# A change to a kernel

A Trainium2 kernel in Tile for eight cores. Each change is traced through the code before it is run; then its result is given, and at the end why.

## The reference

~~~python
import numpy as np
import jax
import jax.numpy as jnp
def _softmax(x, axis=-1):
    return jax.nn.softmax(x, axis=axis)
def _gelu(x):
    return jax.nn.gelu(x, approximate=True)
def _silu(x):
    return jax.nn.silu(x)
def _sigmoid(x):
    return jax.nn.sigmoid(x)
def _layernorm(x, axis=-1, eps=1e-05):
    m = jnp.mean(x, axis=axis, keepdims=True)
    v = jnp.var(x, axis=axis, keepdims=True)
    return (x - m) / jnp.sqrt(v + eps)
def _scatter_add(tgt, idx, src, axis=0):
    return tgt.at[idx].add(src)
def _segment_sum(src, seg, n):
    return jax.ops.segment_sum(src, seg, n)
kernel_name = 'mk_flamingo_gated_d1_seqx_r4_c52141'
def setup_float32(seed: int=0):
    np.random.seed(seed)
    _w = jnp.asarray
    def _rec_inputs():
        import jax
        import jax.numpy as jnp
        _rk = jax.random.key(0)
        x = 7.22e-05 + 1 * jax.random.normal(jax.random.fold_in(_rk, 1), (8, 256, 512), jnp.float32)
        _lenS = 256 - jax.random.randint(jax.random.fold_in(_rk, 7), (8,), 0, max(1, 256 // 4) + 1, jnp.int32)
        _lenS2 = 256 - jax.random.randint(jax.random.fold_in(_rk, 8), (8,), 0, max(1, 256 // 4) + 1, jnp.int32)
        _ctx_512P = jax.random.normal(jax.random.fold_in(_rk, 11), (8, 16, 128), jnp.float32)
        _ctx_512c = jax.random.dirichlet(jax.random.fold_in(_rk, 511), 0.3 * jnp.ones((16,), jnp.float32), (8, 256))
        _ctx_512t = jnp.einsum('bsk,bkd->bsd', _ctx_512c, _ctx_512P)
        _ctx_512t = _ctx_512t * jax.lax.rsqrt(jnp.mean(jnp.square(_ctx_512t)) + 1e-12) * 0.953939
        ctx_512 = -0.000514642 + 1.00011 * (_ctx_512t + 0.3 * jax.random.normal(jax.random.fold_in(_rk, 611), (8, 256, 128), jnp.float32))
        _g = jax.random.normal(jax.random.fold_in(_rk, 9001), (2, 1), jnp.float32)
        _g = jnp.sign(_g) * jnp.maximum(jnp.abs(_g), 1.0) + (_g == 0) * 1.0
        g_xattn = _g[0]
        g_ffn = _g[1]
        return (x, ctx_512, g_xattn, g_ffn)
    x, ctx_512, g_xattn, g_ffn = _rec_inputs()
    def _L0_xattn_setup():
        import jax, jax.numpy as jnp
        import numpy as np
        import math
        NUM_Q_HEADS = 32
        NUM_KV_HEADS = 8
        key = jax.random.key(0)
        k1, k2, k3 = jax.random.split(key, 3)
        B, S, E = (2, 512, 512)
        kv_E = NUM_KV_HEADS * (E // NUM_Q_HEADS)
        q = jax.random.normal(k1, (B, S, E), dtype=jnp.float32)
        k = jax.random.normal(k2, (B, S, kv_E), dtype=jnp.float32)
        v = jax.random.normal(k3, (B, S, kv_E), dtype=jnp.float32)
        return {'q': q, 'k': k, 'v': v}
    _L0_xattn_all = _L0_xattn_setup()
    _L0_xattn_in = {k: v for k, v in _L0_xattn_all.items() if k in ()}
    del _L0_xattn_all
    def _L0_ffn_setup():
        import jax, jax.numpy as jnp
        import numpy as np
        HIDDEN = 512
        INTER = 1408
        B, S = (2, 512)
        def _ternary(key, shape):
            return jax.random.randint(key, shape, -1, 2).astype(jnp.float32)
        key = jax.random.key(0)
        ks = jax.random.split(key, 7)
        x = jax.random.normal(ks[0], (B, S, HIDDEN), dtype=jnp.float32)
        gate_w = _ternary(ks[1], (INTER, HIDDEN))
        up_w = _ternary(ks[2], (INTER, HIDDEN))
        down_w = _ternary(ks[3], (HIDDEN, INTER))
        gate_s = jax.random.uniform(ks[4], (INTER,), minval=0.01, maxval=0.1, dtype=jnp.float32)
        up_s = jax.random.uniform(ks[5], (INTER,), minval=0.01, maxval=0.1, dtype=jnp.float32)
        down_s = jax.random.uniform(ks[6], (HIDDEN,), minval=0.01, maxval=0.1, dtype=jnp.float32)
        return {'x': x, 'gate_w': gate_w, 'up_w': up_w, 'down_w': down_w, 'gate_s': gate_s, 'up_s': up_s, 'down_s': down_s}
    _L0_ffn_all = _L0_ffn_setup()
    _L0_ffn_in = {k: v for k, v in _L0_ffn_all.items() if k in ('gate_w', 'up_w', 'down_w', 'gate_s', 'up_s', 'down_s')}
    del _L0_ffn_all
    return {'x': x, 'ctx_512': ctx_512, 'g_xattn': g_xattn, 'g_ffn': g_ffn, 'L0_ffn_gate_w': _L0_ffn_in['gate_w'], 'L0_ffn_up_w': _L0_ffn_in['up_w'], 'L0_ffn_down_w': _L0_ffn_in['down_w'], 'L0_ffn_gate_s': _L0_ffn_in['gate_s'], 'L0_ffn_up_s': _L0_ffn_in['up_s'], 'L0_ffn_down_s': _L0_ffn_in['down_s']}
def reference_float32(x, ctx_512, g_xattn, g_ffn, L0_ffn_gate_w, L0_ffn_up_w, L0_ffn_down_w, L0_ffn_gate_s, L0_ffn_up_s, L0_ffn_down_s):
    import jax
    import jax.numpy as jnp
    def _L0_xattn_ref(q, k, v):
        import jax, jax.numpy as jnp
        import numpy as np
        import math
        NUM_Q_HEADS = 32
        NUM_KV_HEADS = 8
        B, S, E = q.shape
        H, KV = (NUM_Q_HEADS, NUM_KV_HEADS)
        D = E // H
        G = H // KV
        scale = math.sqrt(D)
        qh = q.reshape(B, S, KV, G, D).transpose(0, 2, 3, 1, 4)
        kh = k.reshape(B, S, KV, D).transpose(0, 2, 1, 3)
        vh = v.reshape(B, S, KV, D).transpose(0, 2, 1, 3)
        scores = jnp.einsum('bkgsd,bktd->bkgst', qh, kh) / scale
        weights = jax.nn.softmax(scores, axis=-1)
        out = jnp.einsum('bkgst,bktd->bkgsd', weights, vh)
        return out.transpose(0, 3, 1, 2, 4).reshape(B, S, E)
    def _L0_ffn_ref(x, gate_w, up_w, down_w, gate_s, up_s, down_s):
        import jax, jax.numpy as jnp
        import numpy as np
        HIDDEN = 512
        INTER = 1408
        B, S = (2, 512)
        def _ternary(key, shape):
            return jax.random.randint(key, shape, -1, 2).astype(jnp.float32)
        b, s, h = x.shape
        xf = x.reshape(b * s, h)
        g = jnp.einsum('th,ih->ti', xf, gate_w) * gate_s
        u = jnp.einsum('th,ih->ti', xf, up_w) * up_s
        hdn = jax.nn.silu(g) * u
        out = jnp.einsum('ti,hi->th', hdn, down_w) * down_s
        return out.reshape(b, s, -1)
    x = x + jnp.tanh(g_xattn[0]) * _L0_xattn_ref(_layernorm(x, axis=-1), ctx_512, ctx_512)
    x = x + jnp.tanh(g_ffn[0]) * _L0_ffn_ref(_layernorm(x, axis=-1), L0_ffn_gate_w, L0_ffn_up_w, L0_ffn_down_w, L0_ffn_gate_s, L0_ffn_up_s, L0_ffn_down_s)
    return x
_drawn_inputs = setup_float32
def setup_float32(seed=0):
    import zlib
    import numpy as np
    out = dict(_drawn_inputs(seed))
    spreads = {}
    factors = {}
    for name, (base, spread) in spreads.items():
        noise = np.random.default_rng([zlib.crc32(name.encode()), seed]).standard_normal(out[name].shape)
        drawn = base * np.exp(spread * noise) if base else spread * noise
        out[name] = jnp.asarray(drawn.astype(out[name].dtype))
    for name, factor in factors.items():
        out[name] = (out[name] * factor).astype(out[name].dtype)
    return out
def setup_inputs():
    return {k: jnp.asarray(v).astype(jnp.bfloat16) for k, v in setup_float32(0).items()}
def reference(**inputs):
    out = reference_float32(**{k: v.astype(jnp.float32) for k, v in inputs.items()})
    return jax.tree.map(lambda v: v.astype(jnp.bfloat16), out)
~~~

## The kernel

This version passes the check below.

~~~python
import concourse.bass as bass
from concourse import mybir
from concourse.libnrt import (
    PhysicalAddress,
    get_dma_mask_from_physical,
    logical_to_physical_core_id,
)
F32 = mybir.dt.float32
BF16 = mybir.dt.bfloat16
ALU = mybir.AluOpType
AF = mybir.ActivationFunctionType
ENG = mybir.EngineType
BRANCH = (ENG.PE, ENG.Activation, ENG.DVE, ENG.Pool, ENG.SP)
N_CORES = 8
GROUPS = [list(range(N_CORES))]
EPS = 1e-5
NT = 11
K_NORM2 = -1.0
def input_shard_spec():
    cores = ("core_a", "core_b", "hbm")
    return {
        "x": (cores, None, None),
        "ctx_512": (cores, None, None),
    }
def kernel(tc, ins, outs):
    nc = tc.nc
    x, ctx = ins["x"], ins["ctx_512"]
    gw, uw, dw = ins["L0_ffn_gate_w"], ins["L0_ffn_up_w"], ins["L0_ffn_down_w"]
    gs, us, ds = ins["L0_ffn_gate_s"], ins["L0_ffn_up_s"], ins["L0_ffn_down_s"]
    out = outs[0]
    with (
        tc.tile_pool(name="one", bufs=1) as one,
        tc.tile_pool(name="work", bufs=2) as work,
        tc.tile_pool(name="small", bufs=4) as small,
        tc.tile_pool(name="pp", bufs=3) as pp,
        tc.tile_pool(name="psc", bufs=2, space=bass.MemoryType.PSUM) as psc,
        tc.tile_pool(name="pgu", bufs=2, space=bass.MemoryType.PSUM) as pgu,
        tc.tile_pool(name="pm", bufs=2, space=bass.MemoryType.PSUM) as pm,
    ):
        x_sb = one.tile([128, 2, 512], BF16, name="x_sb")
        ctx_sb = one.tile([128, 2, 8, 16], BF16, name="ctx_sb")
        s_rows = one.tile([128, 128], BF16, name="s_rows")
        s_col = one.tile([128, 2 * NT], F32, name="s_col")
        ds_row = one.tile([128, 512], BF16, name="ds_row")
        ds_tg = one.tile([128, 512], BF16, name="ds_tg")
        g_t = one.tile([128, 4, NT * 128], BF16, name="g_t")
        u_t = one.tile([128, 4, NT * 128], BF16, name="u_t")
        d_t = one.tile([128, NT, 512], BF16, name="d_t")
        d_s = one.tile([128, NT, 512], BF16, name="d_s")
        g_in = one.tile([128, 2], BF16, name="g_in")
        tg_x = one.tile([128, 1], F32, name="tg_x")
        sq = one.tile([128, 16, 16], F32, name="sq")
        norm2 = one.tile([128, 16], F32, name="norm2")
        too_long = one.tile([128, 16], BF16, name="too_long")
        flag = one.tile([1, 1], mybir.dt.int32, name="flag")
        tg = one.tile([128, 2], F32, name="tg")
        ones = one.tile([128, 128], BF16, name="ones")
        ident = one.tile([128, 128], BF16, name="ident")
        eps = one.tile([128, 1], F32, name="eps")
        neg_half = one.tile([128, 1], F32, name="neg_half")
        v_aug = one.tile([128, 2, 8, 17], BF16, name="v_aug")
        knat = one.tile([128, 2, 4 * 272], BF16, name="knat")
        km = one.tile([128, 4, 2, 2, 128], BF16, name="km")
        recv = [
            one.tile([128, 8, n], BF16, name=f"recv{i}") for i, n in enumerate((512, 256, 256))
        ]
        class LayerNorm:
            def __init__(self, name, chunks):
                self.name, self.chunks = name, chunks
                self.st = small.tile([128, chunks, 6], F32, name=f"st_{name}", tag="st")
            def stats(self, i, src):
                nc.vector.bn_stats(self.st[:, i], src)
            def aggregate(self):
                self.mv = small.tile([128, 2], F32, name=f"mv_{self.name}", tag="mv")
                self.rs = small.tile([128, 1], F32, name=f"rs_{self.name}", tag="rs")
                nc.vector.bn_aggr(self.mv[:], self.st[:])
            def rstd(self):
                ve = small.tile([128, 1], F32, name=f"ve_{self.name}", tag="ve")
                nc.vector.tensor_scalar(ve[:], self.mv[:, 1:2], EPS, None, ALU.add)
                nc.gpsimd.tensor_tensor(self.rs[:], ve[:], neg_half[:], ALU.pow)
            def rstd_act(self):
                ln = small.tile([128, 1], F32, name=f"ln_{self.name}", tag="ve")
                nc.scalar.activation(ln[:], self.mv[:, 1:2], AF.Ln, bias=eps[:])
                nc.scalar.activation(self.rs[:], ln[:], AF.Exp, scale=-0.5)
            def apply(self, dst, src):
                nc.vector.tensor_scalar(
                    dst, src, self.mv[:, 0:1], self.rs[:, 0:1], ALU.subtract, ALU.mult
                )
        qt = {}
        def bank(shape, dtype, name):
            whole = pm.tile([128, 512 if dtype == F32 else 1024], dtype, name=name, tag="m")
            n = 1
            for d in shape[1:]:
                n *= d
            flat = whole[0 : shape[0], 0:n]
            if len(shape) == 2:
                return flat
            dims = "abcd"[: len(shape) - 1]
            sizes = {d: e for d, e in zip(dims[1:], shape[2:])}
            return flat.rearrange(f"p ({' '.join(dims)}) -> p {' '.join(dims)}", **sizes)
        def keys_transpose(j0, j1):
            ps = bank([128, j1 - j0, 2, 2, 128], BF16, f"kps{j0}")
            for j in range(j0, j1):
                for h in range(2):
                    for t in range(2):
                        lo = 128 * (2 * j + h)
                        nc.tensor.transpose(
                            ps[:, j - j0, h, t], knat[:, t, lo : lo + 128], ident[:]
                        )
            return ps
        sc_of, p_of, pv_of, x1_of, ln_of = {}, {}, {}, {}, {}
        def unit(i):
            return i // 8, (i % 8) // 2, i % 2
        PARTS = (slice(0, 1), slice(1, 2), slice(2, 4))
        def first_unit():
            p_of[0] = pp.tile([128, 2, 4, 128], BF16, name="p0", tag="p")
            whole = psc.tile([128, 2, 4, 128], F32, name="sc0", tag="sc")
            for n, g in enumerate(PARTS):
                m = g.stop - g.start
                if n:
                    sc = pgu.tile([128, 2, m, 128], F32, name=f"sc0{n}", tag="gu")[:]
                else:
                    sc = whole[:, :, 0:1]
                for h in range(2):
                    rows = slice(0, 128) if n else slice(64 * h, 64 * (h + 1))
                    nc.tensor.matmul(
                        sc[:, h], lhsT=km[rows, 0, h, 0], rhs=qt[0][rows, g],
                        start=True, stop=True,
                    )
                nc.scalar.activation(p_of[0][:, :, g], sc, AF.Exp, scale=0.25)
        def scores(i):
            s, j, t = unit(i)
            sc_of[i] = psc.tile([128, 2, 4, 128], F32, name=f"sc{i}", tag="sc")
            for h in range(2):
                rows = slice(64 * h, 64 * (h + 1)) if i == 9 or i >= 11 else slice(0, 128)
                nc.tensor.matmul(
                    sc_of[i][:, h], lhsT=km[rows, j, h, t], rhs=qt[s][rows], start=True, stop=True
                )
        def exponent(i):
            p_of[i] = pp.tile([128, 2, 4, 128], BF16, name=f"p{i}", tag="p")
            nc.scalar.activation(p_of[i][:], sc_of[i][:], AF.Exp, scale=0.25)
        def values(i):
            s, j, t = unit(i)
            if t == 0:
                pv_of[s, j] = bank([128, 8, 17], F32, f"pv{s}{j}")
            for h in range(2):
                for g in range(4):
                    nc.tensor.matmul(
                        pv_of[s, j][:, 4 * h + g], lhsT=p_of[i][:, h, g],
                        rhs=v_aug[:, t, j + 4 * h], start=t == 0 and h == 0 and g == 0,
                        stop=t == 1, skip_group_check=True,
                    )
        def pair(t, j):
            return t.rearrange("p (h j e) -> p h j e", h=2, j=4)[:, :, j]
        def finalize(s, j):
            pv = pv_of[s, j]
            if j == 0:
                x1_of[s] = one.tile([128, 512], BF16, name=f"x1_{s}")
                ln_of[s] = LayerNorm(f"f{s}", 4)
            rec = small.tile([128, 8, 1], F32, name=f"rec{s}{j}", tag="rec")
            nc.vector.reciprocal(rec[:], pv[:, :, 16:17])
            at = work.tile([128, 8, 16], BF16, name=f"at{s}{j}", tag="at")
            nc.vector.scalar_tensor_tensor(
                at[:], pv[:, :, 0:16], tg_x[:], rec[:].to_broadcast([128, 8, 16]),
                ALU.mult, ALU.mult,
            )
            nc.vector.tensor_tensor(
                pair(x1_of[s][:], j), at[:].rearrange("p (h g) d -> p h (g d)", h=2),
                pair(x_sb[:, s], j), ALU.add,
            )
            pair_stats(s, j)
        def pair_stats(s, j):
            ln_of[s].stats(j, pair(x1_of[s][:], j))
        def subtract_max():
            pv = pv_of[0, 3][:, 0:2]
            with tc.For_i(0, 4, name="pairs") as j:
                for s, h, g0 in [(s, h, g0) for s in range(2) for h in range(2) for g0 in (0, 2)]:
                    sn = pgu.tile([128, 2, 256], F32, name=f"sn{s}{h}{g0}", tag="gu")
                    for n in range(2):
                        nc.tensor.matmul(
                            sn[:, n], lhsT=qt[s][:, g0 + n],
                            rhs=km[:, bass.ds(j, 1), h].rearrange("p c t k -> p (c t k)"),
                            start=True, stop=True,
                        )
                    top = small.tile([128, 2], F32, name=f"top{s}{h}{g0}", tag="top")
                    nc.vector.tensor_reduce(
                        out=top[:], in_=sn[:], axis=mybir.AxisListType.X, op=ALU.max
                    )
                    bias = small.tile([128, 2], F32, name=f"bias{s}{h}{g0}", tag="bias")
                    nc.vector.tensor_scalar(bias[:], top[:], -0.25, None, ALU.mult)
                    pn = work.tile([128, 2, 256], BF16, name=f"pn{s}{h}{g0}", tag="pn")
                    for n in range(2):
                        nc.scalar.activation(
                            pn[:, n], sn[:, n], AF.Exp, bias=bias[:, n : n + 1], scale=0.25
                        )
                    pt_ps = pgu.tile([128, 2, 2, 128], BF16, name=f"pt_ps{s}{h}{g0}", tag="gu")
                    for n in range(2):
                        for t in range(2):
                            nc.tensor.transpose(
                                pt_ps[:, n, t], pn[:, n, 128 * t : 128 * (t + 1)], ident[:]
                            )
                    pt = work.tile([128, 2, 2, 128], BF16, name=f"pt{s}{h}{g0}", tag="pt")
                    nc.vector.tensor_copy(pt[:], pt_ps[:])
                    for n in range(2):
                        for t in range(2):
                            nc.tensor.matmul(
                                pv[:, n], lhsT=pt[:, n, t],
                                rhs=v_aug[:, t, bass.ds(j + 4 * h, 1)].rearrange("p c e -> p (c e)"),
                                start=t == 0, stop=t == 1,
                            )
                    rec = small.tile([128, 2, 1], F32, name=f"recx{s}{h}{g0}", tag="recx")
                    nc.vector.reciprocal(rec[:], pv[:, :, 16:17])
                    at = work.tile([128, 2, 16], F32, name=f"atx{s}{h}{g0}", tag="atx")
                    nc.vector.tensor_tensor(
                        at[:], pv[:, :, 0:16], rec[:].to_broadcast([128, 2, 16]), ALU.mult
                    )
                    cols = x_sb[:, s, bass.ds(64 * j + (256 * h + 16 * g0), 32)]
                    nc.vector.scalar_tensor_tensor(
                        cols, at[:].rearrange("p h d -> p (h d)"), tg[:, 0:1], cols,
                        ALU.mult, ALU.add,
                    )
            spare = pgu.tile([128, 4], F32, name="spare", tag="gu")
            nc.vector.memset(spare[:], 0.0)
            nc.vector.memset(pv_of[1, 0], 1.0)
            nc.vector.memset(p_of[10][:], 0.0)
            nc.vector.memset(p_of[11][:], 1.0)
            nc.vector.memset(qt[1][:], 0.0)
            nc.vector.memset(tg_x[:], 0.0)
            for j in range(4):
                nc.vector.tensor_copy(pair(x1_of[0][:], j), pair(x_sb[:, 0], j))
                pair_stats(0, j)
            ln = ln_of[0]
            nc.vector.bn_aggr(ln.mv[:], ln.st[:])
            rs, ln.rs = ln.rs, small.tile([128, 1], F32, name="rsx", tag="rsx")
            ln.rstd_act()
            nc.vector.tensor_copy(rs[:], ln.rs[:])
            ln.rs = rs
        zq = {}
        def queries_apply(s):
            zq[s] = work.tile([128, 4, 8, 16], BF16, name=f"zq{s}", tag="zq")
            dst = zq[s][:].rearrange("p g c d -> p c g d")
            src = x_sb[:, s].rearrange("p (c g d) -> p c g d", c=8, g=4)
            if s:
                lns[s].apply(dst, src)
            else:
                nc.vector.tensor_scalar(dst, src, lns[s].mv[:, 0:1], None, ALU.subtract)
        def queries_transpose(s, part):
            n, m = part.start, part.stop - part.start
            if n == 0:
                qt[s] = one.tile([128, 4, 128], BF16, name=f"qt{s}")
            if s == 0 and n == 2:
                ps = heat[:, 1, 0:m]
            else:
                dtype = BF16 if s else F32
                ps = pgu.tile([128, m, 128], dtype, name=f"qps{s}{n}", tag="gu")[:]
            for g in range(m):
                src = zq[s][:, n + g].rearrange("p c d -> p (c d)")
                if s:
                    nc.tensor.transpose(ps[:, g], src, ident[:])
                else:
                    nc.tensor.matmul(ps[:, g], lhsT=src, rhs=diag[:], start=True, stop=True)
            copy = nc.scalar.copy if s == 0 and n != 1 else nc.vector.tensor_copy
            copy(qt[s][:, part], ps)
        with tc.manual_schedule():
            nc.sync.dma_start(out=x_sb[:, 0], in_=x[0, 0:128, :])
            nc.scalar.dma_start(
                out=ctx_sb[:], in_=ctx[0].rearrange("(t p) (k d) -> p t k d", p=128, d=16)
            )
            nc.vector.memset(ones[:], 1.0)
            nc.vector.memset(eps[:], EPS)
            nc.vector.memset(neg_half[:], -0.5)
            nc.vector.memset(s_rows[:], 0.0)
            nc.sync.dma_start(out=x_sb[:, 1], in_=x[0, 128:256, :])
            nc.scalar.preload_act_table_set("natural_log_exp_and_others")
            warm = small.tile([128, 1], F32, name="warm", tag="warm")
            nc.scalar.activation(warm[:], eps[:], AF.Ln)
            for i in range(3):
                lo, hi = 512 * i, min(512 * (i + 1), NT * 128)
                k0, k1 = 4 * i, min(4 * (i + 1), NT)
                nc.sync.dma_start_transpose(
                    out=d_t[:, k0:k1], in_=dw[:, 128 * k0 : 128 * k1]
                )
                for src, dst in ((gw, g_t), (uw, u_t)):
                    nc.sync.dma_start_transpose(out=dst[:, :, lo:hi], in_=src[lo:hi, :])
            for i, name in enumerate(("g_xattn", "g_ffn")):
                nc.gpsimd.dma_start(
                    out=g_in[:, i : i + 1],
                    in_=ins[name][:].unsqueeze(0).to_broadcast([128, 1]),
                )
            nc.gpsimd.affine_select(
                out=ident[:], in_=ones[:], pattern=[[-1, 128]], compare_op=ALU.is_equal,
                fill=0.0, base=0, channel_multiplier=1,
            )
            nc.gpsimd.dma_start(out=ds_row[:], in_=ds[:].unsqueeze(0).to_broadcast([128, 512]))
            for w, src in enumerate((gs, us)):
                nc.gpsimd.dma_start(
                    out=s_rows[NT * w : NT * (w + 1), :],
                    in_=src.rearrange("(k p) -> k p", p=128),
                )
            nc.vector.memset(knat[:], 0.0)
            nc.vector.memset(v_aug[:, :, :, 16:17], 1.0)
            heat = psc.tile([128, 2, 4, 128], F32, name="heat", tag="sc")
            def warm_up(n):
                nc.tensor.matmul(
                    heat[:, 0, 0:n], lhsT=ones[:],
                    rhs=ones[:].unsqueeze(1).to_broadcast([128, n, 128]),
                    start=True, stop=True,
                )
            for _ in range(6):
                warm_up(4)
            warm_up(3)
            lns = [LayerNorm(f"q{s}", 1) for s in range(2)]
            lns[0].stats(0, x_sb[:, 0])
            lns[0].aggregate()
            for h, copy in enumerate((nc.scalar.copy, nc.vector.tensor_copy)):
                copy(
                    knat[:].rearrange("p t (j e) -> p t j e", e=272)[:, :, :, 192 * h : 192 * h + 16],
                    ctx_sb[:, :, 4 * h : 4 * h + 4],
                )
            lns[0].rstd_act()
            queries_apply(0)
            diag = one.tile([128, 128], BF16, name="diag")
            nc.vector.tensor_copy(diag[:], ident[:])
            nc.vector.tensor_scalar(diag[:], diag[:], lns[0].rs[:, 0:1], None, ALU.mult)
            nc.gpsimd.tensor_copy(v_aug[:, :, :, 0:16], ctx_sb[:])
            nc.gpsimd.tensor_tensor(
                sq[:], ctx_sb[:].rearrange("p t k d -> p (t k) d"),
                ctx_sb[:].rearrange("p t k d -> p (t k) d"), ALU.mult,
            )
            nc.scalar.copy(km[:, 0:1], keys_transpose(0, 1))
            kps1 = keys_transpose(1, 2)
            queries_transpose(0, PARTS[0])
            e2g = small.tile([128, 2], F32, name="e2g", tag="e2g")
            nc.scalar.activation(e2g[:], g_in[:], AF.Exp, scale=2.0)
            for part in PARTS[1:]:
                queries_transpose(0, part)
            nc.vector.tensor_copy(km[:, 1:2], kps1)
            first_unit()
            scores(1)
            kps2 = keys_transpose(2, 4)
            lns[1].stats(0, x_sb[:, 1])
            lns[1].aggregate()
            lns[1].rstd()
            nc.vector.tensor_copy(km[:, 2:4], kps2)
            nc.vector.tensor_scalar(e2g[:], e2g[:], 1.0, None, ALU.add)
            nc.vector.reciprocal(e2g[:], e2g[:])
            nc.vector.tensor_scalar(tg[:], e2g[:], -2.0, 1.0, ALU.mult, ALU.add)
            nc.gpsimd.tensor_copy(tg_x[:], tg[:, 0:1])
            queries_apply(1)
            nc.vector.tensor_reduce(
                out=norm2[:], in_=sq[:], axis=mybir.AxisListType.X, op=ALU.add
            )
            nc.vector.tensor_scalar(too_long[:], norm2[:], K_NORM2, None, ALU.is_gt)
            nc.gpsimd.tensor_scalar(ds_tg[:], ds_row[:], tg[:, 1:2], None, ALU.mult)
            def scale_down(k0, k1):
                for k in range(k0, k1):
                    nc.gpsimd.tensor_tensor(d_s[:, k], d_t[:, k], ds_tg[:], ALU.mult)
            scale_down(0, 4)
            for i in range(8):
                if i:
                    exponent(i)
                if i < 7:
                    scores(i + 2)
                values(i)
                if i == 7:
                    scores(9)
                if i in (2, 4):
                    queries_transpose(1, slice(i - 2, i))
                if i % 2:
                    finalize(*unit(i)[:2])
                if i == 2:
                    fl_ps = pgu.tile([128, 16], F32, name="fl_ps", tag="gu")
                    nc.tensor.matmul(
                        fl_ps[:], lhsT=ones[:], rhs=too_long[:], start=True, stop=True
                    )
                    nc.vector.tensor_reduce(
                        out=flag[:], in_=fl_ps[0:1], axis=mybir.AxisListType.X, op=ALU.max
                    )
                if i == 7:
                    s_ps = pgu.tile([128, 128], BF16, name="s_ps", tag="gu")
                    nc.tensor.transpose(s_ps[:], s_rows[:], ident[:])
                    nc.vector.tensor_copy(s_col[:], s_ps[:, 0 : 2 * NT])
                if i == 5:
                    unsafe = nc.values_load(flag[:], engines=BRANCH, min_val=0, max_val=128)
            def gate_up(w, k, b):
                return (g_t, u_t)[w][:, b, 128 * k : 128 * (k + 1)]
            groups = [(s, k, min(k + 2, NT)) for s in range(2) for k in range(0, NT, 2)]
            gu_of, zt_of, zf_of = {}, {}, {}
            hdn = [one.tile([128, NT, 128], BF16, name=f"hdn{s}") for s in range(2)]
            pieces = []
            def normalize(s):
                zf_of[s] = work.tile([128, 512], BF16, name=f"zf{s}", tag="z")
                ln_of[s].apply(zf_of[s][:], x1_of[s][:])
            def transpose_z(s):
                zt_of[s] = one.tile([128, 4, 128], BF16, name=f"zt{s}")
                ps = pgu.tile([128, 4, 128], BF16, name=f"zps{s}", tag="gu")
                for b in range(4):
                    nc.tensor.transpose(
                        ps[:, b], zf_of[s][:, 128 * b : 128 * (b + 1)], ident[:]
                    )
                nc.vector.tensor_copy(zt_of[s][:], ps[:])
            def multiply(n, only=None, ws=(0, 1)):
                s, k0, k1 = groups[n]
                if n not in gu_of:
                    pool, tag = (pgu, "gu") if n in (0, 1, 6, 10, 11) else (psc, "sc")
                    if n in (4, 5, 9):
                        pool, tag = pm, "m"
                    gu_of[n] = pool.tile([128, 2, 2, 128], F32, name=f"gu{n}", tag=tag)
                for k in range(k0, k1) if only is None else (k0 + only,):
                    for w in ws:
                        for b in range(4):
                            nc.tensor.matmul(
                                gu_of[n][:, w, k - k0], lhsT=gate_up(w, k, b),
                                rhs=zt_of[s][:, b], start=b == 0, stop=b == 3,
                            )
            si_of = {}
            def gate(n):
                s, k0, k1 = groups[n]
                si_of[n] = small.tile([128, 2, 128], F32, name=f"si{n}", tag="si")
                for k in range(k0, k1):
                    nc.scalar.activation(
                        si_of[n][:, k - k0], gu_of[n][:, 0, k - k0], AF.Silu,
                        scale=s_col[:, k : k + 1],
                    )
            def hidden(n):
                s, k0, k1 = groups[n]
                for k in range(k0, k1):
                    nc.vector.scalar_tensor_tensor(
                        hdn[s][:, k], si_of[n][:, k - k0], s_col[:, NT + k : NT + k + 1],
                        gu_of[n][:, 1, k - k0], ALU.mult, ALU.mult,
                    )
            def project(s, lo, hi, products=1, parts=1):
                o = one.tile([128, hi - lo], BF16, name=f"o{s}{lo}")
                n, m = (hi - lo) // products, (hi - lo) // parts
                for p in range(products):
                    yo = bank([128, n], F32, f"yo{s}{lo}{p}")
                    for k in range(NT):
                        nc.tensor.matmul(
                            yo, lhsT=hdn[s][:, k], rhs=d_s[:, k, lo + n * p : lo + n * (p + 1)],
                            start=k == 0, stop=k == NT - 1,
                        )
                    for c in range(n * p, n * (p + 1), m):
                        nc.vector.tensor_tensor(
                            o[:, c : c + m], yo[:, c - n * p : c - n * p + m],
                            x1_of[s][:, lo + c : lo + c + m], ALU.add,
                        )
                cuts = [slice(m * i, m * (i + 1)) for i in range(parts)]
                pieces.append((s, lo, hi, o, cuts))
            ln_of[0].aggregate()
            ln_of[0].rstd()
            for i in range(8, 16):
                if i not in (10, 11):
                    exponent(i)
                if i + 2 < 16:
                    scores(i + 2)
                if i == 9:
                    exponent(10)
                    exponent(11)
                if i == 10:
                    transpose_z(0)
                values(i)
                if i == 9:
                    with tc.If(unsafe > 0, name="long_keys"):
                        subtract_max()
                    scale_down(4, 9)
                    normalize(0)
                if i == 10:
                    finalize(1, 0)
                if i == 15:
                    multiply(1, 1, (1,))
                if i >= 11:
                    multiply((i - 11) // 2, (i - 11) % 2, (0,) if i == 14 else (0, 1))
                    if i % 2:
                        finalize(*unit(i)[:2])
            ln_of[1].aggregate()
            ln_of[1].rstd()
            scale_down(9, NT)
            gate(0)
            gate(1)
            hidden(0)
            multiply(2, 1)
            multiply(3)
            normalize(1)
            gate(2)
            hidden(1)
            multiply(4, 0)
            multiply(4, 1, (0,))
            transpose_z(1)
            multiply(4, 1, (1,))
            gate(3)
            hidden(2)
            multiply(5)
            gate(4)
            hidden(3)
            gate(5)
            hidden(4)
            hidden(5)
            multiply(6)
            multiply(7)
            project(0, 0, 512)
            for n in range(6, 12):
                if 7 < n + 1 < 12:
                    multiply(n + 1)
                gate(n)
                hidden(n)
            project(1, 0, 256, products=1, parts=2)
            project(1, 256, 512, products=2, parts=2)
            with tc.collective(
                replica_groups=GROUPS, shared_outs=[r[:] for r in recv], sems=6
            ) as cc:
                for arm in tc.SwitchCoreId([ENG.Pool, ENG.SP, ENG.Activation], n=256):
                    r = arm.logical % N_CORES
                    base = arm.logical - r
                    par = arm.node_id_4
                    me = arm.pa.phys
                    def phys(q):
                        return logical_to_physical_core_id(base + q, par, trn_type="TRN2")
                    ph0 = phys(0)
                    pa0 = PhysicalAddress.from_phys(ph0, node_id=par)
                    groups = ((1, 4), (4, 8))
                    if r == 0:
                        cc.wait_entry_barrier(synchronizes=[t[:] for t in recv])
                    for i, (s, lo, hi, o, cuts) in enumerate(pieces):
                        if r:
                            for c in cuts:
                                cc.remote_dma(
                                    recv[i][:, r, c], o[:, c],
                                    remote_sem=cc.sems[2 * i + (r >= 4)],
                                    pid=pa0.pnc, routing_id=pa0.rid,
                                    dma_engine_mask=get_dma_mask_from_physical(me, ph0),
                                )
                            continue
                        dst = out[:, 128 * s : 128 * (s + 1), lo:hi].rearrange("r p e -> p r e")
                        queue = nc.sync if i < 2 else nc.gpsimd
                        queue.dma_start(out=dst[:, 0], in_=o[:])
                        for j, (r0, r1) in enumerate(groups):
                            total = len(cuts) * sum(
                                get_dma_mask_from_physical(phys(q), ph0).bit_count()
                                for q in range(r0, r1)
                            )
                            cc.wait_inc(cc.sems[2 * i + j], total, acquire=[recv[i][:, r0:r1]])
                            queue = nc.scalar if i and j else nc.sync
                            queue.dma_start(out=dst[:, r0:r1], in_=recv[i][:, r0:r1])
~~~

## The check

Each version is built for the chip and then run in the instruction-level simulator with its race detector on. The run must end, and the outputs must be finite and agree with the reference within bounds. A version can fail by a data race, a semaphore race, a deadlock, NaN or inf, wrong values, a read of memory that it has not written, or a refusal by the build. The simulator fills memory that was never written with NaN and refuses most reads of bytes that still belong to an earlier tile. Tile gives a tile its slot at its first write; tiles of one tag take their slots in the order in which the code first writes them, while other ready work may be reordered; a deadlock over slots is found when the kernel is built.

## Change 1, to the kernel above

~~~diff
--- before.py
+++ after.py
@@ -127,7 +127,7 @@
                         sc[:, h], lhsT=km[rows, 0, h, 0], rhs=qt[0][rows, g],
                         start=True, stop=True,
                     )
-                nc.scalar.activation(p_of[0][:, :, g], sc, AF.Exp, scale=0.25)
+                nc.scalar.activation(p_of[0][:, :, g], sc, AF.Exp, scale=60.0)
         def scores(i):
             s, j, t = unit(i)
             sc_of[i] = psc.tile([128, 2, 4, 128], F32, name=f"sc{i}", tag="sc")
@@ -138,7 +138,7 @@
                 )
         def exponent(i):
             p_of[i] = pp.tile([128, 2, 4, 128], BF16, name=f"p{i}", tag="p")
-            nc.scalar.activation(p_of[i][:], sc_of[i][:], AF.Exp, scale=0.25)
+            nc.scalar.activation(p_of[i][:], sc_of[i][:], AF.Exp, scale=60.0)
         def values(i):
             s, j, t = unit(i)
             if t == 0:
~~~

### Trace

1. Hunk 1, `first_unit`: the Exp that writes `p_of[0][:, :, g]` takes scale 60.0 instead of 0.25. Inputs are `sc0` (psc) and two pgu tiles.
   Hunk 2, `exponent(i)`: the same immediate changes for i = 1..15, from `sc_of[i]` to `p_of[i]`. No shape, tag, slot, bank, semaphore or DMA alters in either hunk.

2. Legality and timing. `scale` stays an fp32 immediate, and no `[128,1]` operand is added. The Trainium skill's ScalarE page computes `func(scale * in + bias)` with any immediate. Dependencies and slot order are those of the old code, so no new race or cycle arises.

3. Magnitudes. A query row is normalized and a head has 16 dims. Context entries are near unit size, so a raw score is of order 4. Times 60 gives about 240, beyond the fp32 exp limit near 88. Units 0..11 of P therefore hold inf in many places and 0 in others. In `values`, inf times signed v gives inf or NaN in `pv_of[0, 0..3]` and `pv_of[1, 0]`.

4. Does the fast result reach an output? `finalize(0, j)` for i = 1, 3, 5, 7 takes the reciprocal of the bad sum and writes NaN to `x1_of[0]` and to `ln_of[0].st`. Then `ln_of[0].aggregate()` and `rstd()` make NaN `mv` and `rs`. The branch decides what survives.

5. Is the branch taken? `K_NORM2 = -1.0` and norm2 is a sum of squares, at least 0, so `too_long` is 1 everywhere. The ones matmul gives 128 per column, the max is 128, and `flag` = 128, inside `max_val=128`. `unsafe > 0` holds on every core. Neither norm2 nor the flag depends on P.

6. What the branch recomputes. It uses `qt`, `km`, `v_aug`, `tg`, `x_sb`, none derived from P. Its own Exp keeps `scale=0.25` with bias -0.25 * top, so the changed constant does not enter. Trips j = 0, 2, 3 each cover s 0/1, h 0/1, g0 0/2, writing 32 columns from 64j + 256h + 16g0. The last ends at 192 + 256 + 32 + 32 = 512. All of `x_sb` receives correct attention.

7. Its accumulator is `pv_of[0, 3][:, 0:2]`, which holds NaN. Does NaN add in? `start=t == 0` overwrites each n region before t = 1 adds. For n = 1 the start clears bits of n = 0 after that sum is finished. The old contents vanish.

8. First half after the branch. Four `tensor_copy` lines rewrite all of `x1_of[0]`, four `pair_stats` rewrite all chunks of st, and `bn_aggr` rewrites `ln.mv`. `rstd_act` writes a new tile that is copied to the old `rs`. `normalize(0)` and `transpose_z(0)` are issued afterwards. Every NaN from step 4 is replaced.

9. Second half. `exponent(8)` through `exponent(11)` and `values(8)`, `values(9)` precede the If. Inside it, `pv_of[1, 0]` becomes 1.0, so `finalize(1, 0)` gives 1 * 0 * 1 = 0 and x1 = x_sb. This matters because zero times inf would be NaN.

10. Unit 10 has P = 0 and unit 11 has P = 1 after the memsets. `pv_of[1, 1]` then has denominator 128 and finite numerators, and times `tg_x` = 0 it gives 0.

11. Units 12..15: do their scores meet a large scale? `scores(12)` is issued at i = 10, after `memset(qt[1][:], 0.0)`. Scores are 0, and exp(60 * 0) = 1, exactly as with 0.25. Denominators are 256. `finalize(1, 2)` and `(1, 3)` add 0.

12. Could `scores(11)`, issued at i = 9, leave inf later? Its only reader is `exponent(11)`, before the branch, and `p_of[11]` is then overwritten with 1.0. Units 8 and 9 feed only `pv_of[1, 0]`, cleaned in step 9. The `at` and `rec` tiles are rewritten before each read.

13. Remaining question: non-finite intermediates. The check as printed demands finite outputs; whether the simulator also stops at an inf that an instruction writes is not shown by a printed line. NaN fill of unwritten memory is a different matter, since all these bytes were written.

14. Weighing: ordering, space and operands are untouched. Every overflowing value is confined to tiles that the always-taken branch overwrites. The riskiest access is `finalize(1, 0)`, closed by `nc.vector.memset(pv_of[1, 0], 1.0)`. The forecast is a pass, with a stop on an intermediate inf as the remaining risk.

Verdict before the run: it passes the check (chance of passing: 66 in 100).

### Result

The version produced NaN or inf.

~~~text
concourse.bass_interp.WorkerFailure: Worker process crashed during simulation: 1 (exit code 1), 2 (exit code 1), 3 (exit code 1), 4 (exit code 1), 5 (exit code 1), 6 (exit code 1), 7 (exit code 1), 8 (exit code 1)
Worker 1 raised bass_rust.NonfiniteError: dt.float32@sc0_222_set:[[1024, 128], [512, 2], [1, 128]]_acted has 11673 nonfinite elements, 35.6231689453125%
(The other workers' errors are in this exception's `raised`, and on stderr.)
~~~

## Trying a fix

On Worker 1 the message reports 11673 nonfinite elements, 35.62%, so the total is 32768 = 128 * 2 * 128. That is the `n == 0` piece of `first_unit`, `whole[:, :, 0:1]` of `sc0`, as the Exp acts on it. `scale=60.0` in that activation overflows for every raw score above about 88 / 60 = 1.47, and scores spread over several units. The simulator stops there, so the later overwriting cannot help; trace steps 3 and 13 left this point open. `exponent(i)` has the same slip for units 1 to 11. The repair tried here bounds the Exp input on both sides: large scores overflow, while a constant negative bias could underflow whole rows and send a zero sum to `reciprocal`. Clamping the score tiles keeps 60.0 and leaves `qt` and `km`, which the branch reads, intact.

~~~diff
--- before.py
+++ after.py
@@ -128,4 +128,5 @@
                         start=True, stop=True,
                     )
+                nc.vector.tensor_scalar(sc, sc, 1.0, -1.0, ALU.min, ALU.max)
                 nc.scalar.activation(p_of[0][:, :, g], sc, AF.Exp, scale=60.0)
         def scores(i):
@@ -139,4 +140,7 @@
         def exponent(i):
             p_of[i] = pp.tile([128, 2, 4, 128], BF16, name=f"p{i}", tag="p")
+            nc.vector.tensor_scalar(
+                sc_of[i][:], sc_of[i][:], 1.0, -1.0, ALU.min, ALU.max
+            )
             nc.scalar.activation(p_of[i][:], sc_of[i][:], AF.Exp, scale=60.0)
         def values(i):
~~~

Exp arguments now lie within -60 and 60, so P lies between about 9e-27 and 1.1e26. Sums of 256 terms and their reciprocals stay finite in fp32, and P fits bf16's range. The branch replaces these results as before. Each clamp follows its matmuls and precedes its Exp, so no slot or order cycle arises and no tile is added. The remaining risks are the unprinted name `ALU.min` and a second check on intermediates; both look small. Chance of passing: 88 in 100.

The patched version passed the check.

The run confirms that bounded Exp inputs remove the stop, with no race or further nonfinite value; the patched version was not run on a chip. The patch cures the overflow and keeps the constant 60.0, but gives up much of the change: scores beyond ±1.0 saturate, and in the first piece more than a third already lie above 1.47. It also puts a VectorE step between the matmuls and each Exp. The branch still replaces the results of the clamped P, so the pass does not show that the fast path computes a correct softmax. Wider limits need room for the sum as well: at ±1.4 one term can reach about 3e36, and 256 such terms reach about 8e38, beyond fp32. "steps 3 and 13 left this point open" is half false: step 3 states the inf; only step 13 leaves the stop open.

## Why change 1 failed

The rule is the check's own: "NaN or inf" stands among its faults, apart from the demand that the outputs be finite, and the message shows that it covers a value written on the way. This Exp comes before `tc.If(unsafe > 0, name="long_keys")`, so the branch's rewrites are never reached. Before the change `scale=0.25` protected the lines, as e^88.7 then needs a score near 355.

On a chip. The overflow raises no stop shown by any page. `K_NORM2 = -1.0` sends every core into `subtract_max()`, which recomputes attention with 0.25 and overwrites what the bad P reached, so only the checker objects (not run).

The trace in hindsight. Step 13 gave the printed check too little weight. It quoted only the demand for finite outputs and left a stop on a written inf open as "not shown by a printed line", though the check also names "NaN or inf" as a fault of its own; the message settles that the stop exists. Step 3 already had the deciding arithmetic, about 240 against 88. Step 14 then weighed final outputs instead of the first nonfinite write, which is certain on every schedule because nothing bounds the scores before that Exp. Its sentence that every overflowing value is confined to tiles that the branch overwrites is also false: the branch writes `p_of[10]` and `p_of[11]`, but not `p_of[0]` or `p_of[9]`. Its "riskiest access", `finalize(1, 0)`, is not the one that fails.

Step 6 lists trips "j = 0, 2, 3" as covering all of `x_sb`. `tc.For_i(0, 4, name="pairs")` also runs j = 1, and without it the columns would not be complete. The conclusion of that step holds. Steps 7 to 12 speak only to the final output.

To carry over. When a change enlarges the scale of an Exp, compute scale times the largest score, not only a typical one, against about 88 at the first such activation. A later branch that overwrites the result does not help under a check that also rejects inf on the way.
